# A change to a kernel

A Trainium2 kernel in raw Bass. Each change is traced through the code before it is run; then its result is given, and at the end why.

## The inputs

From the reference program:

~~~python
kernel_name = 'mk_decoder_preln_d2_seqx_r8_2e7b72'
~~~

The reference program's inputs, by name, type and shape:

~~~text
x: float32 [128, 64, 128]
ctx_1024: float32 [128, 64, 128]
mask_BxSxS2_ff0: float32 [128, 64, 64]
L0_attn_Wq: float32 [128, 1024]
L0_attn_Wkv: float32 [128, 128]
L0_attn_Wout: float32 [1024, 128]
L0_attn_bout: float32 [128]
L0_attn_rel_emb: float32 [32, 16]
L0_xattn_Wq: float32 [128, 128]
L0_xattn_bq: float32 [128]
L0_xattn_Wk: float32 [128, 128]
L0_xattn_bk: float32 [128]
L0_xattn_Wv: float32 [128, 128]
L0_xattn_bv: float32 [128]
L0_xattn_Wo: float32 [128, 128]
L0_xattn_bo: float32 [128]
L0_ffn_clip_x: float32 [1]
L0_ffn_clip_down: float32 [1]
L0_ffn_w_gate: float32 [352, 128]
L0_ffn_w_up: float32 [352, 128]
L0_ffn_w_down: float32 [128, 352]
L1_attn_norm1_w: float32 [128]
L1_attn_norm2_w: float32 [128]
L1_attn_g_wq: float32 [128, 128]
L1_attn_g_kv_down: float32 [128, 32]
L1_attn_g_k_up: float32 [32, 32]
L1_attn_g_v_up: float32 [32, 32]
L1_attn_g_wo: float32 [128, 128]
L1_attn_l_wq: float32 [128, 128]
L1_attn_l_wk: float32 [128, 32]
L1_attn_l_wv: float32 [128, 32]
L1_attn_l_wo: float32 [128, 128]
L1_xattn_Wq: float32 [128, 1024]
L1_xattn_bq: float32 [1024]
L1_xattn_Wk: float32 [128, 1024]
L1_xattn_bk: float32 [1024]
L1_xattn_Wv: float32 [128, 1024]
L1_xattn_bv: float32 [1024]
L1_xattn_Wo: float32 [1024, 128]
L1_xattn_bo: float32 [128]
L1_ffn_weight: float32 [128, 128]
L1_ffn_aux_weight1: float32 [128, 128]
L1_ffn_aux_weight2: float32 [128, 128]
L1_ffn_bias: float32 [128]
~~~

## The kernel

This version passes the check below. Parts that the changes do not touch are left out, as marked.

~~~python
from contextlib import ExitStack
import numpy as np
import concourse.bass as bass
from concourse import mybir
F32 = mybir.dt.float32
BF16 = mybir.dt.bfloat16
ALU = mybir.AluOpType
ACT = mybir.ActivationFunctionType
AX = mybir.AxisListType
P = 128
D = 128
S = 64
HEADS = 16
DH = 64
HD = 8
# ... lines 16 to 26 left out
CONSTS = {}
def constants():
    cols, at = [], 0
    def put(name, a):
        nonlocal at
        full = np.zeros((P, a.shape[1]), np.float32)
        full[:a.shape[0]] = a
        CONSTS[name] = (at, a.shape[0], a.shape[1])
        cols.append(full)
        at += a.shape[1]
    put("ident", np.eye(P, dtype=np.float32))
# ... lines 38 to 60 left out
def after(eng, sem, t, back=0, per=1):
    if isinstance(t, int) and t - back < 0:
        return
    eng.wait_ge(sem, (t - back + 1) * per)
def gate(k, eng):
    eng.sem_inc(k["gates"], 1)
def landed(eng, sems, t, s, back=0):
    if isinstance(t, int) and t - back < 0:
        return
    eng.wait_ge(sems[s], (t - s - back) * 8 + 16)
def skewed(eng, n, pieces, unroll=2, whole_blocks=False):
    deepest = max(lag for lag, _ in pieces)
    start = min(-(-(deepest + 4) // unroll) * unroll, n)
    def step(u, parity):
        for lag, piece in pieces:
            t = u - lag
            if not isinstance(t, int) or 0 <= t < n:
                piece(t, (parity - lag) % unroll)
    for u in range(start):
        step(u, u % unroll)
    if start < n:
        if whole_blocks:
            eng.addr_align(256, max_nops=0)
        with eng.Fori(start // unroll, n // unroll) as i:
            for m in range(unroll):
                step(i * unroll + m, m)
    for u in range(n, n + deepest):
        step(u, u % unroll)
def tile_of(tensor, t):
    return tensor[:, t * D:(t + 1) * D] if isinstance(t, int) else tensor[:, bass.ds(t * D, D)]
# ... lines 91 to 95 left out
def const(k, name):
    at, rows, width = CONSTS[name]
    return k["constant"][0:rows, at:at + width]
def allocator(nc, ctx, prefix):
    def sb(name, shape, dt=F32):
        return ctx.enter_context(nc.sbuf_tensor(f"{prefix}_{name}", shape, dt))
    def ps(name, dt=F32):
        return ctx.enter_context(nc.psum_tensor(f"{prefix}_{name}", [P, 2048 // (4 if dt == F32 else 2)], dt))
    def sem(name):
        handle = ctx.enter_context(nc.semaphore(f"{prefix}_{name}"))
        USED.add(handle.num)
        return handle
# ... lines 108 to 121 left out
    sb, _, _ = allocator(k["nc"], res, "late")
# ... lines 123 to 128 left out
def load_late_weights(k, sp, loaded):
    dr = k["dram"]
# ... lines 131 to 134 left out
    for to, frm in parts:
        sp.dma_start(to, frm, allow_slow_non_contiguous=True).then_inc(loaded, 16)
    sp.wait_ge(loaded, 16 * len(parts))
def setup(k, res, first):
    nc, dr = k["nc"], k["dram"]
    sb, _, _ = allocator(nc, res, "w")
    k["constant"] = sb("constant", [P, CW])
    k["X"] = sb("x", [P, k["NT"] * D])
    k["H"] = sb("h", [P, k["NT"] * D])
# ... lines 144 to 173 left out
    with ExitStack() as ctx:
        sb, ps, sem = allocator(nc, ctx, "prep")
# ... lines 176 to 200 left out
        ident = const(k, "ident")
        loads = []
        def load(dst, src):
            loads.append((dst, src))
        load(k["constant"][:, :], dr["constants"])
        load(rel[:, :], dr["L0_attn_rel_emb"])
        load(k["a_wq"][:, :], dr["L0_attn_Wq"])
        for c in range(2):
            load(k["a_wkk"][:, c, :], dr["L0_attn_Wkv"][:, 0:DH])
        load(k["a_wv"][:, :], dr["L0_attn_Wkv"][:, DH:2 * DH])
        load(k["a_wo"][:, :, :], dr["L0_attn_Wout"].rearrange("(c p) n -> p c n", p=P))
        load(xwo[:, :, :], dr["L1_xattn_Wo"].rearrange("(c p) n -> p c n", p=P))
        load(k["l_bias"][:, :], dr["L1_ffn_bias"].rearrange("(p a) -> p a", a=1))
        for n, name in enumerate(("L0_attn_bout", "L0_xattn_bo", "L1_xattn_bo")):
            load(rows[0:1, n, :], dr[name].rearrange("(a n) -> a n", a=1))
        for name, dst in (("L0_xattn_Wq", "cwq"), ("L0_xattn_Wk", "cwk"), ("L0_xattn_Wv", "cwv"),
                          ("L0_xattn_Wo", "cwo"), ("L1_ffn_weight", "lw"),
                          ("L1_ffn_aux_weight1", "la1"), ("L1_ffn_aux_weight2", "la2")):
            load(sq[dst][:, :], dr[name])
        for name, dst in (("L0_xattn_bq", k["c_bq"]), ("L0_xattn_bk", k["c_bk"])):
            load(dst[:, :], dr[name].rearrange("(p a) -> p a", a=1))
        load(cbv[:, :], dr["L0_xattn_bv"].rearrange("(p a) -> p a", a=1))
        for n, name in enumerate(("L0_ffn_clip_x", "L0_ffn_clip_down")):
            load(k["f_clip"][:, n:n + 1], dr[name].rearrange("(a n) -> a n", a=1).to_broadcast([P, 1]))
        for n, name in enumerate(("L0_ffn_w_gate", "L0_ffn_w_up")):
            for c, (f0, fn) in enumerate(FCH):
                load(fw[0:fn, 3 * n + c, 0:D], dr[name][f0:f0 + fn, :])
        load(fw[:, 6, :], dr["L0_ffn_w_down"])
        for n, name in enumerate(("L1_attn_norm1_w", "L1_attn_norm2_w")):
            load(nw[:, n:n + 1], dr[name].rearrange("(p a) -> p a", a=1))
        load(raw_s[0][:, 0:D], dr["L1_attn_g_wq"])
        load(kvd[:, :], dr["L1_attn_g_kv_down"])
        load(kvup[:, 0:32], dr["L1_attn_g_k_up"])
        load(kvup[:, 32:64], dr["L1_attn_g_v_up"])
        load(raw_s[1][:, 0:D], dr["L1_attn_l_wq"])
        load(raw_s[1][:, D:D + 32], dr["L1_attn_l_wk"])
        load(raw_s[1][:, D + 32:D + 64], dr["L1_attn_l_wv"])
        for n, name in enumerate(("L1_attn_g_wo", "L1_attn_l_wo")):
            for pair in range(2):
                for q in range(4):
                    load(k["s_wo"][n][pair * 64 + q * 16:pair * 64 + q * 16 + 16, :],
                         dr[name][pair * 64:pair * 64 + 64, :].rearrange("(g r d) c -> r g d c", g=2, d=HD)[q])
        load(xbv[:, :], dr["L1_xattn_bv"].rearrange("(c p) -> p c", p=P))
        with nc.Block() as block:
            @block.sync
            def _(sp):
                sp.dma_start(*loads[0]).then_inc(first_loaded, 16)
                for to, frm in loads[2::2]:
                    sp.dma_start(to, frm, allow_slow_non_contiguous=True).then_inc(loaded, 16)
                for c0 in range(0, k["NT"], 8):
                    n = min(8, k["NT"] - c0)
                    sp.dma_start(k["X"][:, c0 * D:(c0 + n) * D].rearrange("p (t d) -> p t d", d=D),
                                 dr["x"].rearrange("(t p) d -> p t d", p=P)[:, c0:c0 + n, :]).then_inc(x_loaded, 16)
                sp.wait_ge(loaded, 16 * (len(loads) - 2))
                sp.wait_ge(x_loaded, 16 * -(-k["NT"] // 8))
# ... lines 256 to 271 left out
            def _(pe):
# ... lines 273 to 282 left out
                for n, name in enumerate(("cwq", "cwk", "cwv", "cwo")):
                    pe.transpose(pa[:, n * D:(n + 1) * D], sq[name][:, :], ident)
                pe.transpose(pb[:, 0:D], sq["lw"][:, :], ident)
                pe.transpose(pb[0:32, D:2 * D], kvd[:, :], ident).then_inc(tposed, 1)
# ... lines 287 to 300 left out
                for n in range(6):
                    fn = FCH[n % 3][1]
                    bank = pf if n < 3 else pg
                    pe.transpose(bank[:, (n % 3) * D:(n % 3) * D + fn], fq[0:fn, n, 0:D], ident[0:fn, 0:fn])
                for c, (f0, fn) in enumerate(FCH):
                    pe.transpose(ph[0:fn, c * D:(c + 1) * D], fq[:, 6, f0:f0 + fn], ident)
                pe.matmul(ph[:, 3 * D:4 * D], k["ones"][:, :], fdiag[:, :], start=True, stop=True).then_inc(fT, 1)
            @block.vector
            def _(dve):
# ... lines 310 to 312 left out
                for e in range(2):
                    for n, bank in enumerate((pc, pd)):
                        src = bank[:, :].rearrange("p (j h e) -> p h j e", h=8, e=2)[:, :, :, e]
                        dve.scalar_tensor_tensor(out=k["a_bias"][:, e, :, n * 32:n * 32 + 32], in0=src, scalar=float(DH) ** 0.5,
# ... lines 317 to 354 left out
                dve.tensor_scalar(fdiag[:, :], ident, fscale[:, 6:7], None, ALU.mult).then_inc(fd, 1)
# ... lines 356 to 370 left out
def new_norm(nc, ctx, prefix):
    sb, ps, sem = allocator(nc, ctx, prefix + "n")
    return {"stats": sb("stats", [P, 2, 6]), "mv": sb("mv", [P, 2, 2]), "ve": sb("ve", [P, 2]), "rstd": sb("rstd", [P, 2]),
            "xn": sb("xn", [P, 2, D]), "xT": sb("xT", [P, 2, P]),
            "stats_done": sem("stats"), "mv_done": sem("mean_var"), "ve_done": sem("var_eps"), "rstd_done": sem("rstd"),
            "xn_done": sem("normed"), "xT_psum": sem("xT_psum"), "xT_done": sem("xT")}
def norm_measure(k, norm, dve, src, t, s):
    dve.bn_stats(norm["stats"][:, s, :], src).then_inc(norm["stats_done"], 1)
# ... lines 379 to 388 left out
def norm_apply(norm, dve, src, t, s):
    after(dve, norm["rstd_done"], t)
    after(dve, norm["xT_psum"], t, 2)
    dve.tensor_scalar(norm["xn"][:, s, :], src, norm["mv"][:, s, 0:1], norm["rstd"][:, s:s + 1],
                      ALU.subtract, ALU.mult).then_inc(norm["xn_done"], 1)
def wide_self_attention(k):
    nc, NT, X = k["nc"], k["NT"], k["X"]
    ident = const(k, "ident")
    scale = float(DH) ** -0.5
    with ExitStack() as ctx:
        sb, ps, sem = allocator(nc, ctx, "sa")
        norm = new_norm(nc, ctx, "sa")
# ... lines 401 to 410 left out
        misc = ps("misc")
# ... lines 412 to 415 left out
        q_psum, q_done, kv_psum, k_done, v_done = sem("q_psum"), sem("q"), sem("kv_psum"), sem("k"), sem("v")
# ... lines 417 to 420 left out
        with nc.Block() as block:
            @block.tensor
            def _(pe):
                def turn(t, four):
# ... lines 425 to 427 left out
                    after(pe, v_done, t, 1, per=3)
                    pe.transpose(misc[:, 0:P], norm["xn"][:, s, :], ident).then_inc(norm["xT_psum"], 1)
                def key_value(t, four):
                    s = four % 2
                    xT = norm["xT"]
                    after(pe, norm["xT_done"], t)
                    pe.matmul(misc[:, P:2 * P], k["a_wkk"][:, :, :].rearrange("p a b -> p (a b)"), xT[:, s, :], start=True, stop=True)
                    pe.matmul(misc[:, 2 * P:2 * P + DH], xT[:, s, :], k["a_wv"][:, :], start=True, stop=True).then_inc(kv_psum, 1)
                def queries(t, four):
                    s = four % 2
                    for b in range(2):
# ... lines 439 to 443 left out
                        last.then_inc(q_psum, 1)
                def scores(t, four):
# ... lines 446 to 449 left out
                    for ch in range(8):
                        for e in range(2):
                            for b in range(2):
                                r, i = slice(e * 64, e * 64 + 64), slice(b * 64, b * 64 + 64)
                                last = pe.matmul(qs[e][i, ch * S:(ch + 1) * S], qT[r, s, ch, i], kT[r, s, i], start=True, stop=True)
                    last.then_inc(s_psum, 1)
                def turn_probs(t, four):
                    s = four % 2
                    after(pe, prob_done, t)
                    for e in range(2):
                        after(pe, p_done, t, 1, per=2)
                        for m in range(4):
                            last = pe.transpose(pp[e][:, m * P:(m + 1) * P],
                                                sc[:, s, e, 2 * m:2 * m + 2, :].rearrange("p a b -> p (a b)"), ident)
                        last.then_inc(p_psum, 1)
                def attend(t, four):
                    s = four % 2
                    after(pe, v_done, t, per=3)
# ... lines 468 to 470 left out
                    for b in range(2):
                        for u in range(2):
                            for e in range(2):
                                r = slice(u * 64, u * 64 + 64)
# ... lines 475 to 484 left out
                skewed(pe, NT, [(2, scores), (1, turn), (4, attend), (1, key_value), (1, queries), (3, turn_probs), (4, output)], 4)
            @block.scalar
            def _(act):
                def turned(t, four):
                    s = four % 2
                    after(act, norm["xT_psum"], t)
                    after(act, q_psum, t, 2, per=2)
                    act.activation(norm["xT"][:, s, :], misc[:, 0:P], ACT.Copy).then_inc(norm["xT_done"], 1)
                def key_value(t, four):
# ... lines 494 to 496 left out
                    act.activation(kT[:, s, :], misc[:, P:2 * P], ACT.Copy).then_inc(k_done, 1)
                    after(act, o_psum, t, 4)
                    act.activation(vx[:, four, 0, :], misc[:, 2 * P:2 * P + DH], ACT.Copy).then_inc(v_done, 1)
                    for r in range(2):
                        act.activation(vx[r * 64:r * 64 + 64, four, 1, :], misc[64 - r * 64:128 - r * 64, 2 * P:2 * P + DH],
                                       ACT.Copy).then_inc(v_done, 1)
                def queries(t, four):
                    s = four % 2
                    after(act, s_psum, t, 2)
                    for b in range(2):
                        act.wait_ge(q_psum, t * 2 + b + 1)
                        act.activation(qT[:, s, 4 * b:4 * b + 4, :].rearrange("p c i -> p (c i)"), qs[b][:, :], ACT.Copy).then_inc(q_done, 1)
# ... lines 509 to 512 left out
                def probsT(t, four):
                    s = four % 2
                    after(act, o_psum, t, 2)
                    for e in range(2):
                        act.wait_ge(p_psum, t * 2 + e + 1)
                        act.activation(pt[:, s, e, :, :, :].rearrange("p m b i -> p (m b i)"), pp[e][:, :], ACT.Copy).then_inc(p_done, 1)
                def outT(t, four):
# ... lines 520 to 522 left out
                    for u in range(2):
                        act.activation(oT[:, s, u, :, :].rearrange("p m i -> p (m i)"), oo[u][:, :], ACT.Copy).then_inc(o_done, 1)
                skewed(act, NT, [(1, turned), (4, outT), (1, key_value), (1, queries), (2, exponent), (3, probsT)], 4)
            @block.vector
            def _(dve):
# ... lines 528 to 559 left out
                skewed(dve, NT, [(5, residual), (0, measure), (2, softmax), (0, apply), (4, copy_x), (2, sums)], 4)
            @block.gpsimd
            def _(pool):
                def rsqrt(t, four):
                    norm_rsqrt(k, norm, pool, t, four % 2)
                def normalise(t, four):
                    s = four % 2
                    after(pool, inv_done, t)
                    v = sc[:, s, :, :, :].rearrange("p e c j -> p (e c) j")
                    pool.tensor_tensor(v, v, bcast(rs[:, s, :], 2, S), ALU.mult).then_inc(prob_done, 1)
                skewed(pool, NT, [(0, rsqrt), (2, normalise)], 4)
def wide_cross_attention(k):
    nc, NT, X = k["nc"], k["NT"], k["X"]
    ident = const(k, "ident")
    scale = float(DH) ** -0.5
    with ExitStack() as ctx:
        sb, ps, sem = allocator(nc, ctx, "xa")
        norm = new_norm(nc, ctx, "xa")
        last = new_norm(nc, ctx, "la")
        th = sb("th", [P, 2, P])
# ... lines 580 to 586 stand in the diff
        vx = sb("vx", [P, 4, 2, 4, 2, DH])
        sc = sb("sc", [P, 2, 2, 8, S])
        mx = sb("mx", [P, 2, 16])
        sm = sb("sm", [P, 2, 16])
        rs = sb("rs", [P, 2, 16])
        pt = sb("pt", [P, 2, 2, 4, 2, S])
        oT = sb("oT", [P, 2, 2, 4, P])
        xb = sb("xb", [P, 2, D])
        misc = ps("misc")
        qs = [ps("qs0"), ps("qs1")]
        pp = [ps("pp0"), ps("pp1")]
# ... lines 598 to 604 stand in the diff
        p_psum, p_done, o_psum, o_done = sem("probsT_psum"), sem("probsT"), sem("outT_psum"), sem("outT")
        y_psum, xb_done, x_done = sem("y_psum"), sem("x_plus_bias"), sem("x")
        with nc.Block() as block:
# ... lines 608 to 617 stand in the diff
                    to = to[t * P:(t + 1) * P, :] if isinstance(t, int) else to[bass.ds(t * P, P), :]
                    sp.dma_start(to, out[:, s, :]).then_inc(stored[s], 16)
                skewed(sp, NT, [(0, load), (10, store)])
                for s in range(2):
                    sp.wait_ge(stored[s], 16 * len(range(s, NT, 2)))
            @block.tensor
            def _(pe):
# ... lines 625 to 636 stand in the diff
                    after(pe, last["xT_done"], t, 1)
                    after(pe, tanh_done, t, 2)
                    pe.transpose(misc[:, 2 * P:3 * P], last["xn"][:, s, :], ident).then_inc(last["xT_psum"], 1)
                def product(t, four):
                    s = four % 2
                    after(pe, last["xT_done"], t)
                    after(pe, tanh_done, t, 1)
                    pe.matmul(misc[:, 3 * P:4 * P], k["l_w"][:, :], last["xT"][:, s, :], start=True, stop=True).then_inc(product_psum, 1)
                def turn_back(t, four):
                    s = four % 2
                    after(pe, tanh_done, t)
                    after(pe, out_done, t, 1)
                    pe.wait_ge(x_done, min(t + 5, NT) if isinstance(t, int) else t + 5)
# ... lines 650 to 657 stand in the diff
                            b = (r + order) % 2
                            final = pe.matmul(oo[order][r * 64:r * 64 + 64, :].rearrange("p (m c) -> p m c", m=4),
                                             cT[:, s, b * 64:b * 64 + 64], wv[:, :, r, :], start=True, stop=True)
                        final.then_inc(v_psum, 1)
                def queries(t, four):
                    s = four % 2
                    after(pe, norm["xT_done"], t)
                    for b in range(2):
                        after(pe, shifted, t, 1, per=2)
                        for c in range(4):
                            ch = 4 * b + c
                            final = pe.matmul(qs[b][:, c * P:(c + 1) * P], k["x_wq"][:, ch * P:(ch + 1) * P],
                                             norm["xT"][:, s, :], start=True, stop=True)
# ... lines 671 to 677 stand in the diff
                            ch = 4 * b + c
                            final = pe.matmul(pp[b][:, c * P:(c + 1) * P], k["x_wk"][:, ch * P:(ch + 1) * P],
                                             cT[:, s, :], start=True, stop=True)
                        final.then_inc(k_psum, 1)
                def scores(t, four):
                    s = four % 2
                    after(pe, q_done, t, per=2)
                    after(pe, k_done, t, per=2)
                    gate(k, pe)
                    for ch in range(8):
                        for e in range(2):
                            for b in range(2):
                                r, i = slice(e * 64, e * 64 + 64), slice(b * 64, b * 64 + 64)
                                final = pe.matmul(qs[e][i, ch * S:(ch + 1) * S], qT[r, s, ch, i], kT[r, s, ch, i], start=True, stop=True)
                    final.then_inc(s_psum, 1)
                def turn_probs(t, four):
                    s = four % 2
                    after(pe, prob_done, t)
                    pe.wait_ge(k_done, 2 * (min(t + 2, NT) if isinstance(t, int) else t + 2))
                    for e in range(2):
                        for m in range(4):
                            final = pe.transpose(pp[e][:, m * P:(m + 1) * P],
                                                sc[:, s, e, 2 * m:2 * m + 2, :].rearrange("p a b -> p (a b)"), ident)
                        final.then_inc(p_psum, 1)
                def attend(t, four):
                    s = four % 2
                    after(pe, p_done, t, per=2)
                    pe.wait_ge(v_done, 2 * (min(t + 3, NT) if isinstance(t, int) else t + 3))
                    gate(k, pe)
                    for m in range(4):
                        for b in range(2):
                            for u in range(2):
                                for e in range(2):
                                    r = slice(u * 64, u * 64 + 64)
                                    final = pe.matmul(oo[u][e * 64:e * 64 + 64, (2 * m + b) * S:(2 * m + b + 1) * S],
                                                     vx[r, four, (b + u) % 2, m, e, :], pt[r, s, e, m, b, :], start=True, stop=True)
                    final.then_inc(o_psum, 1)
                def output(t, four):
                    s = four % 2
                    after(pe, o_done, t, per=2)
                    after(pe, x_done, t, 1)
                    after(pe, out_done, t, 6)
                    for n in range(8):
                        final = pe.matmul(yy[:, 0:D], oT[:, s, n % 2, n // 2, :], k["x_wo"][:, n, :], start=(n == 0), stop=(n == 7))
                    final.then_inc(y_psum, 1)
                skewed(pe, NT, [(2, scores), (1, turn), (6, turn_last), (7, product), (3, turn_probs), (1, values), (1, queries), (3, attend),
                                (1, keys), (3, output), (8, turn_back)], 4, whole_blocks=True)
            @block.scalar
# ... lines 726 to 736 stand in the diff
                    after(act, last["xT_psum"], t)
                    after(act, product_psum, t, 1)
                    act.activation(last["xT"][:, s, :], misc[:, 2 * P:3 * P], ACT.Copy).then_inc(last["xT_done"], 1)
                def tanh(t, four):
                    s = four % 2
                    after(act, product_psum, t)
                    after(act, back_psum, t, 2)
                    act.activation(th[:, s, :], misc[:, 3 * P:4 * P], ACT.Tanh, bias=k["l_bias"][:, 0:1]).then_inc(tanh_done, 1)
                def values(t, four):
                    after(act, o_psum, t, 4)
                    for order in range(2):
                        act.wait_ge(v_psum, t * 2 + order + 1)
                        act.activation(vx[:, four, order, :, :, :].rearrange("p m e d -> p (m e d)"), oo[order][:, :], ACT.Copy).then_inc(v_done, 1)
                def exponent(t, four):
                    s = four % 2
                    after(act, shifted, t, per=2)
                    act.activation(sc[:, s, :, :, :], sc[:, s, :, :, :], ACT.Exp, scale=scale).then_inc(exp_done, 1)
                def probsT(t, four):
                    s = four % 2
                    after(act, o_psum, t, 2)
                    for e in range(2):
                        act.wait_ge(p_psum, t * 2 + e + 1)
                        act.activation(pt[:, s, e, :, :, :].rearrange("p m b i -> p (m b i)"), pp[e][:, :], ACT.Copy).then_inc(p_done, 1)
                def outT(t, four):
# ... lines 761 to 763 left out
                    for u in range(2):
                        act.activation(oT[:, s, u, :, :].rearrange("p m i -> p (m i)"), oo[u][:, :], ACT.Copy).then_inc(o_done, 1)
                skewed(act, NT, [(1, turned), (6, turned_last), (7, tanh), (3, probsT), (1, values), (2, exponent), (3, outT)], 4)
            @block.vector
            def _(dve):
# ... lines 769 to 772 left out
                def queries(t, four):
                    s = four % 2
                    after(dve, s_psum, t, 2)
                    for b in range(2):
                        dve.wait_ge(q_psum, t * 2 + b + 1)
                        dve.tensor_tensor(qT[:, s, 4 * b:4 * b + 4, :], qs[b][:, :].rearrange("p (c i) -> p c i", c=4),
                                          bcast(k["x_bq"][:, 4 * b:4 * b + 4], 2, P), ALU.add).then_inc(q_done, 1)
                def keys(t, four):
                    s = four % 2
                    after(dve, s_psum, t, 2)
                    for b in range(2):
                        dve.wait_ge(k_psum, t * 2 + b + 1)
# ... lines 785 to 820 left out
                def finish(t, four):
                    s = four % 2
                    after(dve, back_psum, t)
                    landed(dve, stored, t, s, 2)
                    dve.tensor_tensor(out[:, s, :], yy[:, 2 * P:3 * P], tile_of(X, t), ALU.add).then_inc(out_done, 1)
                skewed(dve, NT, [(4, residual), (9, finish), (2, softmax), (0, measure), (5, measure_last), (3, copy_x), (2, sums),
                                 (1, queries), (0, apply), (5, apply_last), (1, keys)], 4)
            @block.gpsimd
            def _(pool):
# ... lines 830 to 838 left out
                skewed(pool, NT, [(0, rsqrt), (5, rsqrt_last), (2, normalise)], 4)
def narrow_cross_attention(k):
    nc, NT, X = k["nc"], k["NT"], k["X"]
    ident = const(k, "ident")
    quarter = const(k, "head_of_quarter")
    scale = float(HD) ** -0.5
    with ExitStack() as ctx:
        sb, ps, sem = allocator(nc, ctx, "ca")
        norm = new_norm(nc, ctx, "ca")
        cx = sb("cx", [P, 2, D])
        xcT = sb("xcT", [P, 2, 2 * P])
        mask = sb("mask", [P, 2, S])
        qT = sb("qT", [P, 2, P])
        kT = sb("kT", [P, 2, P])
        kz = sb("kz", [P, 2, 4, P])
        vz = sb("vz", [P, 4, 2, 4, 64])
        vo = sb("vo", [P, 2, 32])
        sc = sb("sc", [P, 4, HEADS, S])
        mx = sb("mx", [P, 2, HEADS])
        pt = sb("pt", [P, 2, 8, P])
        rden = sb("rden", [P, 2, P])
        oT = sb("oT", [P, 2, P])
        xb = sb("xb", [P, 2, D])
        off = sb("off", [P, 2])
        m1, m2 = ps("m1"), ps("m2")
        pp = [ps("pp0"), ps("pp1")]
        ss = ctx.enter_context(nc.psum_tensor("ca_ss", [P, 4, 512], F32))
# ... lines 866 to 871 stand in the diff
        v_done, s_psum, biased, max_done, shifted = (sem("v"), sem("scores_psum"), sem("scores"), sem("row_max"), sem("shifted"))
        exp_done, p_psum, p_done, a_psum, inv_done, o_done = (sem("exp"), sem("probsT_psum"), sem("probsT"),
                                                              sem("outT_psum"), sem("inverse"), sem("outT"))
        y_psum, xb_done, x_done, off_done = sem("y_psum"), sem("x_plus_bias"), sem("x"), sem("offset")
        with nc.Block() as block:
            @block.sync
            def _(sp):
                def load(t, s):
                    at = slice(t * P, (t + 1) * P) if isinstance(t, int) else bass.ds(t * P, P)
                    after(sp, xT_psum, t, 2)
# ... lines 882 to 888 stand in the diff
                    s = four % 2
                    after(pe, norm["xn_done"], t)
                    landed(pe, ctx_in, t, s)
                    after(pe, xT_done, t, 1)
                    after(pe, x_done, t, 7)
                    pe.transpose(m1[:, 0:P], norm["xn"][:, s, :], ident).then_inc(norm["xT_psum"], 1)
                    pe.transpose(m1[:, P:2 * P], cx[:, s, :], ident).then_inc(xT_psum, 1)
                def project(t, four):
                    s = four % 2
                    after(pe, xT_done, t)
                    after(pe, q_done, t, 1)
                    after(pe, k_done, t, 1)
                    after(pe, v_done, t, 1, per=4)
                    pe.matmul(m2[:, 0:P], k["c_wq"][:, :], xcT[:, s, 0:P], start=True, stop=True)
                    pe.matmul(m2[:, P:2 * P], k["c_wk"][:, :], xcT[:, s, P:2 * P], start=True, stop=True)
                    pe.matmul(m2[:, 2 * P:3 * P], xcT[:, s, P:2 * P], k["c_wv"][:, :], start=True, stop=True).then_inc(qkv_psum, 1)
                def scores(t, four):
                    s = four % 2
                    after(pe, q_done, t)
# ... lines 908 to 911 left out
                    for g in range(4):
                        for b in range(2):
                            r, i = slice(g * 32, g * 32 + 32), slice(b * 64, b * 64 + 64)
                            last = pe.matmul(ss[i, g, 0:256], qT[r, s, i], kz[r, s, :, i], start=True, stop=True)
                    last.then_inc(s_psum, 1)
                def attend(t, four):
                    s = four % 2
                    after(pe, v_done, t, per=4)
                    after(pe, p_done, t, per=2)
                    after(pe, o_done, t, 1)
                    pe.wait_ge(biased, min(t + 4, NT) * 2 if isinstance(t, int) else (t + 4) * 2)
                    gate(k, pe)
                    for b in range(2):
                        for q in range(2):
                            for c in range(4):
                                i = slice(b * 64, b * 64 + 64)
# ... lines 928 to 934 left out
                def turn_probs(t, four):
                    after(pe, exp_done, t)
                    for b in range(2):
                        after(pe, p_done, t, 1, per=2)
                        for n in range(4):
                            h = 8 * b + 2 * n
                            last = pe.transpose(pp[b][:, n * P:(n + 1) * P],
                                                sc[:, four, h:h + 2, :].rearrange("p a b -> p (a b)"), ident)
                        last.then_inc(p_psum, 1)
                def output(t, four):
                    s = four % 2
                    after(pe, o_done, t)
                    after(pe, x_done, t, 1)
                    pe.wait_ge(xT_done, min(t + 7, NT) if isinstance(t, int) else t + 7)
                    pe.matmul(m1[:, 2 * P:3 * P], oT[:, s, :], k["c_wo"][:, :], start=True, stop=True).then_inc(y_psum, 1)
                pe.wait_ge(zeroed, 2)
                pe.wait_ge(one, 4)
                skewed(pe, NT, [(3, scores), (2, project), (1, turn), (6, attend), (5, turn_probs), (7, output)], 4)
            @block.scalar
            def _(act):
                def turned(t, four):
# ... lines 956 to 961 stand in the diff
                    after(act, qkv_psum, t)
                    after(act, kz_done, t, 2)
                    act.activation(kT[:, s, :], m2[:, P:2 * P], ACT.Identity, bias=k["c_bk"][:, 0:1]).then_inc(k_done, 1)
                    after(act, s_psum, t, 2)
                    act.activation(qT[:, s, :], m2[:, 0:P], ACT.Identity, bias=k["c_bq"][:, 0:1], scale=scale).then_inc(q_done, 1)
                def values(t, four):
                    after(act, a_psum, t, 4)
                    for r in range(2):
                        for b in range(2):
                            act.activation(vz[r * 64:r * 64 + 64, four, b, :, :].rearrange("p c (q w) -> p (c q) w", q=2)[:, :, r * HD:r * HD + HD],
                                           m2[b * 64:b * 64 + 64, 2 * P:3 * P].rearrange("p (n e d) -> p n e d", e=2, d=HD)[:, :, r, :],
                                           ACT.Copy).then_inc(v_done, 1)
                def exponent(t, four):
                    after(act, shifted, t)
                    act.activation(sc[:, four, :, :], sc[:, four, :, :], ACT.Exp).then_inc(exp_done, 1)
                def probsT(t, four):
                    s = four % 2
                    after(act, a_psum, t, 2)
                    for b in range(2):
                        act.wait_ge(p_psum, t * 2 + b + 1)
                        act.activation(pt[:, s, 4 * b:4 * b + 4, :].rearrange("p a b -> p (a b)"), pp[b][:, :], ACT.Copy).then_inc(p_done, 1)
                def apply(t, four):
                    s = four % 2
                    after(act, off_done, t)
                    after(act, norm["xT_psum"], t, 2)
# ... lines 987 to 990 left out
                skewed(act, NT, [(2, queries_keys), (1, turned), (2, values), (4, exponent), (5, probsT), (0, apply)], 4)
            @block.vector
            def _(dve):
# ... lines 994 to 1001 left out
                def softmax(t, four):
                    s = four % 2
                    landed(dve, mask_in, t, s)
# ... lines 1005 to 1028 left out
                for e in range(2):
                    for q in range(2):
                        at = (2 * q + e) * HD
                        dve.memset(vo[e * 64:e * 64 + 64, q, at:at + HD], 1.0).then_inc(one, 1)
                skewed(dve, NT, [(8, residual), (0, measure), (3, softmax), (6, normalise), (0, offset)], 4)
            @block.gpsimd
            def _(pool):
# ... lines 1036 to 1049 left out
                skewed(pool, NT, [(4, shift), (0, rsqrt), (2, blocks), (6, copy_x)], 4)
def ffn(k):
    nc, NT, X, H = k["nc"], k["NT"], k["X"], k["H"]
    ident = const(k, "ident")
    NG = NT // GROUP
    GW = GROUP * P
    with ExitStack() as ctx:
        sb, ps, sem = allocator(nc, ctx, "ff")
        HT = sb("hidden", [P, 3, NT * P])
# ... lines 1059 to 1085 left out
        with nc.Block() as block:
            @block.scalar
            def _(act):
                act.activation(sig[:, :], k["f_clip"][:, :], ACT.Exp, scale=-1.0).then_inc(e_done, 1)
                act.activation(identb[:, :], ident, ACT.Copy)
# ... lines 1091 to 1095 left out
                skewed(act, NG, [(2, apply)], 4)
            @block.vector
            def _(dve):
# ... lines 1099 to 1112 left out
                def largest(g, s):
                    after(dve, normed, g, per=GROUP)
                    cols = slice(g * GW, (g + 1) * GW) if isinstance(g, int) else bass.ds(g * GW, GW)
                    to = xmax[:, g:g + 1] if isinstance(g, int) else xmax[:, bass.ds(g, 1)]
                    dve.tensor_reduce(to, H[:, cols], AX.X, ALU.max, apply_absolute_value=True).then_inc(top_done, 1)
                skewed(dve, NG, [(2, offsets), (0, statistics), (4, largest), (0, mean_variance)], 4)
# ... lines 1119 to 1126 left out
            def _(pool):
# ... lines 1128 to 1134 left out
                skewed(pool, NG, [(0, rsqrt)], 4)
                pool.wait_ge(top_done, NG + 1)
                pool.partition_all_reduce(alltop[:, 0:1], top[:, 0:1], P, bass.bass_isa.ReduceOp.max).then_inc(all_done, 1)
        with ExitStack() as c2:
# ... lines 1139 to 1146 left out
            r1, r2, q_done, t_psum, t_done = sem2("rounded"), sem2("clipped"), sem2("quantised"), sem2("xT_psum"), sem2("xT")
            g_psum, u_psum, s_done, h_done = sem2("gate_psum"), sem2("up_psum"), sem2("silu"), sem2("hidden")
            top2, all2 = sem2("top"), sem2("all_top")
            def group_of(tensor, g):
                return tensor[:, g * GW:(g + 1) * GW] if isinstance(g, int) else tensor[:, bass.ds(g * GW, GW)]
            with nc.Block() as block:
                @block.vector
                def _(dve):
# ... lines 1155 to 1158 left out
                    def hidden(c):
                        f0, fn = FCH[c]
                        def piece(g, s):
                            dve.wait_ge(u_psum, g * 3 + c + 1)
                            dve.wait_ge(s_done, g * 3 + c + 1)
                            cols = slice(g * GW, (g + 1) * GW) if isinstance(g, int) else bass.ds(g * GW, GW)
# ... lines 1165 to 1167 left out
                    def largest(g, s):
                        cols = slice(g * GW, (g + 1) * GW) if isinstance(g, int) else bass.ds(g * GW, GW)
                        at = slice(g, g + 1) if isinstance(g, int) else bass.ds(g, 1)
                        after(dve, h_done, g, per=3)
                        dve.tensor_reduce(amax[:, at, 0:2].rearrange("p g c -> p (g c)"), HT[:, 0:2, cols], AX.X, ALU.max, apply_absolute_value=True)
                        dve.tensor_reduce(amax[0:96, at, 2], HT[0:96, 2, cols], AX.X, ALU.max, apply_absolute_value=True).then_inc(top2, 1)
                    skewed(dve, NG, [(5, hidden(0)), (2, integers), (5, hidden(1)), (5, hidden(2)), (6, largest)], 4)
# ... lines 1175 to 1180 left out
                def _(pool):
# ... lines 1182 to 1185 left out
                    skewed(pool, NG, [(1, clipped)], 4)
                    pool.wait_ge(top2, NG + 1)
                    pool.partition_all_reduce(alltop[:, 1:2], top[:, 1:2], P, bass.bass_isa.ReduceOp.max).then_inc(all2, 1)
                @block.tensor
                def _(pe):
# ... lines 1191 to 1203 left out
                    skewed(pe, NG, [(3, turn), (4, products)], 4)
                @block.scalar
                def _(act):
                    def scaled(g, s):
                        after(act, q_done, g, 4)
                        act.activation(xr[:, s, :], group_of(H, g), ACT.Copy, bias=MAGIC, scale=sinv[:, 0:1]).then_inc(r1, 1)
                    def turned(g, s):
                        after(act, t_psum, g)
                        after(act, u_psum, g, 2, per=3)
                        act.activation(xqT[:, s % 2, :], tp[s % 2][:, 0:GW], ACT.Copy).then_inc(t_done, 1)
# ... lines 1214 to 1218 left out
                    skewed(act, NG, [(3, turned), (0, scaled), (4, silu)], 4)
        with ExitStack() as c3:
# ... lines 1221 to 1226 left out
            with nc.Block() as block:
                @block.vector
                def _(dve):
                    def clip_high(g, s):
                        cols = slice(g * GW, (g + 1) * GW) if isinstance(g, int) else bass.ds(g * GW, GW)
# ... lines 1232 to 1246 left out
                    skewed(dve, NG, [(0, clip_high), (3, scale_down), (0, clip_low), (3, residual_x)])
                @block.scalar
                def _(act):
                    def integers(g, s):
                        after(act, r2, g, per=3)
                        after(act, y_psum, g, 2)
                        for c, (f0, fn) in enumerate(FCH):
                            act.activation(hq[0:fn, s, c, :], hr[0:fn, s, c, :], ACT.Copy, bias=-MAGIC).then_inc(q_done, 1)
                    skewed(act, NG, [(1, integers)])
                @block.tensor
                def _(pe):
# ... lines 1258 to 1265 left out
                    skewed(pe, NG, [(2, down)])
def narrow_self_attention(k, local):
    nc, NT, X, H = k["nc"], k["NT"], k["X"], k["H"]
    ident = const(k, "ident")
# ... lines 1270 to 1275 left out
    with ExitStack() as ctx:
        sb, ps, sem = allocator(nc, ctx, "lo" if local else "gl")
# ... lines 1278 to 1296 left out
        misc, qkv, tq, tk, av, yy = ps("misc"), ps("qkv"), ps("tq"), ps("tk"), ps("av"), ps("yy")
# ... lines 1298 to 1304 left out
        with nc.Block() as block:
            if not local:
                @block.sync
                def _(sp):
                    load_late_weights(k, sp, late_loaded)
            @block.tensor
            def _(pe):
                def turn(t, four):
# ... lines 1313 to 1315 left out
                    pe.transpose(misc[:, 0:P], hn[:, s, :], ident).then_inc(sg["hT_psum"], 1)
# ... lines 1317 to 1323 left out
                def turn_queries_keys(t, four):
# ... lines 1325 to 1328 left out
                    for r in range(4):
                        pe.transpose(tq[0:32, r * P:(r + 1) * P], qn[:, s, r, :, :].rearrange("p g d -> p (g d)"), ident)
                    pe.transpose(tk[0:32, 0:P], kn[:, s, :, :].rearrange("p g d -> p (g d)"), ident).then_inc(sg["qkT_psum"], 1)
# ... lines 1332 to 1352 left out
                def turn_out(t, four):
# ... lines 1354 to 1356 left out
                    pe.transpose(yy[:, 0:P], o[:, s, :, :].rearrange("p h d -> p (h d)"), ident).then_inc(sg["outT_psum"], 1)
# ... lines 1358 to 1363 left out
                skewed(pe, NT, [(4, turn_queries_keys), (6, turn_out), (2, project), (5, attend), (6, output), (1, turn), (4, scores)], 4)
            @block.scalar
            def _(act):
                def turned(t, four):
# ... lines 1368 to 1370 left out
                    act.activation(hT[:, s, :], misc[:, 0:P], ACT.Copy).then_inc(sg["hT"], 1)
                def values(t, four):
# ... lines 1373 to 1375 left out
                    for b in range(2):
                        for e in range(2):
                            act.activation(vz[e * 64:e * 64 + 64, four, :, b, e, 0:HD],
                                           qkv[b * 64:b * 64 + 64, D + 32:D + 64].rearrange("p (n e d) -> p n e d", n=2, e=2)[:, :, e, :],
                                           ACT.Copy).then_inc(sg["v"], 1)
                def queriesT(t, four):
# ... lines 1382 to 1384 left out
                    act.activation(qT[0:32, s, :, :, :].rearrange("p b r i -> p r b i"),
                                   tq[0:32, :].rearrange("p (r b i) -> p r b i", r=4, b=2), ACT.Copy).then_inc(sg["qT"], 1)
                def key_blocks(t, four):
# ... lines 1388 to 1390 left out
                    for g in range(KVG):
                        act.activation(kz[0:32, s, :, g, :], tk[0:32, 0:P].rearrange("p (b j) -> p b j", b=2), ACT.Copy,
# ... lines 1393 to 1400 left out
                def outT(t, four):
                    s = four % 2
                    after(act, sg["outT_psum"], t)
                    act.activation(oT[:, s, :], yy[:, 0:P], ACT.Copy).then_inc(sg["outT"], 1)
                act.wait_ge(sg["ones"], 2)
                skewed(act, NT, [(4, queriesT), (6, outT), (4, key_blocks), (2, values), (1, turned), (4, exponent)], 4)
            @block.vector
            def _(dve):
# ... lines 1409 to 1515 left out
                for n in range(2):
                    for b in range(2):
                        dve.tensor_copy(qT[64:P, n, b, :, :], bcast(ident[64:P, 64:P], 1, 4)).then_inc(sg["masked"], 1)
# ... lines 1519 to 1521 left out
                if local:
                    skewed(dve, NT, [(4, qk_apply), (7, residual), (0, rms_measure), (1, rms_apply), (7, residual_x), (0, rms_mean),
                                     (2, rotate), (0, rms_square), (2, rotate_sum), (0, rms_epsilon), (2, qk_measure),
                                     (5, invert_sums), (2, qk_sum), (5, divide), (2, qk_epsilon)], 4)
                else:
                    skewed(dve, NT, [(6, qk_apply), (9, residual), (0, hidden), (1, normed_hidden), (3, rms_apply), (0, hidden_mean),
                                     (2, rms_measure), (0, hidden_epsilon), (2, rms_mean), (4, rotate), (2, rms_square),
                                     (4, rotate_sum), (2, rms_epsilon), (4, qk_measure), (7, invert_sums), (4, qk_sum),
                                     (7, divide), (4, qk_epsilon)], 4)
            @block.gpsimd
            def _(pool):
                def rsqrt(t, four):
                    s = four % 2
                    after(pool, sg["var_eps"], t)
                    after(pool, sg["hidden"], t, 2)
                    pool.tensor_tensor(rstd[:, s:s + 1], ve[:, s:s + 1], k["neg_half"][:, 0:1], ALU.pow).then_inc(sg["rstd"], 1)
                def rms_rsqrt(t, four):
                    s = four % 2
                    after(pool, sg["rms_ve"], t)
                    after(pool, sg["normed"], t, 2)
                    pool.tensor_tensor(rms[:, s:s + 1], ms[:, s:s + 1], k["neg_half"][:, 0:1], ALU.pow).then_inc(sg["rms"], 1)
                def qk_rsqrt(t, four):
                    s = four % 2
                    after(pool, sg["qk_mse"], t)
                    after(pool, sg["qkn"], t, 2, per=2)
                    pool.tensor_tensor(qk_r[:, s, :], qk_ms[:, s, :], k["neg_half"][:, 0:NQK], ALU.pow).then_inc(sg["qk_r"], 1)
                shift = 0 if local else 2
                front = [] if local else [(0, rsqrt)]
# ... lines 1550 to 1555 stand in the diff
    with ExitStack() as resident:
        with ExitStack() as first:
            setup(k, resident, first)
            clear_semaphores(nc)
            phases[0]()
            clear_semaphores(nc)
        for n, p in enumerate(phases[1:], 1):
            if n == 3:
                late_weights(k, resident)
            p()
            clear_semaphores(nc)
def kernel(**inputs):
    import concourse.bacc as bacc
    from concourse.bass_utils import run_bass_kernel_spmd as run
    nc = bacc.Bacc("TRN2", target_bir_lowering=False, num_devices=1)
    arrays, dram = {}, {}
    for name, a in list(inputs.items()) + [("constants", constants())]:
        a = np.ascontiguousarray(a)
        if a.ndim == 3:
            a = a.reshape(-1, a.shape[-1])
        arrays[f"in_{name}_dram"] = a
        dram["mask" if name.startswith("mask") else name] = nc.dram_tensor(
            f"in_{name}_dram", a.shape, mybir.dt.from_np(a.dtype), kind="ExternalInput").ap()
    shape = inputs["x"].shape
    tokens = shape[0] * shape[1]
    dram["out"] = nc.dram_tensor("out_dram", (tokens, D), F32, kind="ExternalOutput").ap()
    build(nc, dram, tokens // P)
    r = run(nc, [arrays], core_ids=[0])
    return r.results[0]["out_dram"].reshape(shape)
~~~

## The check

Each version is built for the chip and then run in the instruction-level simulator with its race detector on. The run must end, and the outputs must be finite and agree with the reference within bounds. A version can fail by a data race, a semaphore race, a deadlock, NaN or inf, wrong values, a read of memory that it has not written, or a refusal by the build. The simulator fills memory that was never written with NaN and refuses most reads of bytes that still belong to an earlier tile.

## Change 1, to the kernel above

~~~diff
--- before.py
+++ after.py
@@ -580,7 +580,6 @@
         out = sb("out", [P, 2, D])
         product_psum, tanh_done, back_psum, out_done = sem("product_psum"), sem("tanh"), sem("back_psum"), sem("out")
         stored = [sem(f"stored{s}") for s in range(2)]
-        cx = sb("cx", [P, 2, D])
         cT = sb("cT", [P, 2, P])
         qT = sb("qT", [P, 2, 8, P])
         kT = sb("kT", [P, 2, 8, P])
@@ -598,7 +597,6 @@
         oo = [ps("oo0"), ps("oo1")]
         yy = ps("yy")
         ctx_in = [sem(f"ctx_in{s}") for s in range(2)]
-        cT_psum, cT_done = sem("cT_psum"), sem("cT")
         q_psum, q_done, k_psum, k_done, v_psum, v_done = sem("q_psum"), sem("q"), sem("k_psum"), sem("k"), sem("v_psum"), sem("v")
         s_psum, max_done, shifted = sem("scores_psum"), sem("row_max"), sem("shifted")
         exp_done, sum_done, inv_done, prob_done = sem("exp"), sem("row_sum"), sem("inverse"), sem("probs")
@@ -608,10 +606,10 @@
             @block.sync
             def _(sp):
                 def load(t, s):
-                    after(sp, cT_psum, t, 2)
-                    src = k["dram"]["ctx_1024"]
-                    src = src[t * P:(t + 1) * P, :] if isinstance(t, int) else src[bass.ds(t * P, P), :]
-                    sp.dma_start(cx[:, s, :], src).then_inc(ctx_in[s], 16)
+                    after(sp, k_psum, t, 2, per=2)
+                    after(sp, v_psum, t, 2, per=2)
+                    at = slice(t * P, (t + 1) * P) if isinstance(t, int) else bass.ds(t * P, P)
+                    sp.dma_start(cT[:, s, :], k["ctxT"][at, :]).then_inc(ctx_in[s], 16)
                 def store(t, s):
                     after(sp, out_done, t)
                     to = k["dram"]["out"]
@@ -625,12 +623,10 @@
                 def turn(t, four):
                     s = four % 2
                     after(pe, norm["xn_done"], t)
-                    landed(pe, ctx_in, t, s)
                     after(pe, norm["xT_done"], t, 1)
                     after(pe, last["xT_done"], t, 6)
                     after(pe, tanh_done, t, 7)
                     pe.transpose(misc[:, 0:P], norm["xn"][:, s, :], ident).then_inc(norm["xT_psum"], 1)
-                    pe.transpose(misc[:, P:2 * P], cx[:, s, :], ident).then_inc(cT_psum, 1)
                 def turn_last(t, four):
                     s = four % 2
                     after(pe, last["xn_done"], t)
@@ -650,8 +646,9 @@
                     pe.transpose(yy[:, 2 * P:3 * P], th[:, s, :], ident).then_inc(back_psum, 1)
                 def values(t, four):
                     s = four % 2
-                    after(pe, cT_done, t)
+                    landed(pe, ctx_in, t, s)
                     after(pe, o_done, t, 3, per=2)
+                    after(pe, v_done, t, 1, per=2)
                     wv = k["x_wv"][:, :].rearrange("p (m u c) -> p m u c", m=4, u=2)
                     for order in range(2):
                         for r in range(2):
@@ -671,7 +668,7 @@
                         final.then_inc(q_psum, 1)
                 def keys(t, four):
                     s = four % 2
-                    after(pe, cT_done, t)
+                    landed(pe, ctx_in, t, s)
                     for b in range(2):
                         after(pe, p_done, t, 2, per=2)
                         for c in range(4):
@@ -726,11 +723,10 @@
             def _(act):
                 def turned(t, four):
                     s = four % 2
-                    after(act, cT_psum, t)
+                    after(act, norm["xT_psum"], t)
                     after(act, last["xT_psum"], t, 5)
                     after(act, product_psum, t, 6)
-                    after(act, k_psum, t, 2, per=2)
-                    act.activation(cT[:, s, :], misc[:, P:2 * P], ACT.Copy).then_inc(cT_done, 1)
+                    after(act, q_psum, t, 2, per=2)
                     act.activation(norm["xT"][:, s, :], misc[:, 0:P], ACT.Copy).then_inc(norm["xT_done"], 1)
                 def turned_last(t, four):
                     s = four % 2
@@ -866,6 +862,7 @@
         num, den = ss[:, 0, 256:384], ss[:, 0, 384:512]
         ctx_in = [sem(f"ctx_in{s}") for s in range(2)]
         mask_in = [sem(f"mask_in{s}") for s in range(2)]
+        kept = [sem(f"kept{s}") for s in range(2)]
         zeroed, one = sem("zeroed"), sem("ones")
         xT_psum, xT_done, qkv_psum, q_done, k_done, kz_done = (sem("xcT_psum"), sem("xcT"), sem("qkv_psum"), sem("q"),
                                                                sem("k"), sem("k_blocks"))
@@ -882,7 +879,13 @@
                     sp.dma_start(cx[:, s, :], k["dram"]["ctx_1024"][at, :]).then_inc(ctx_in[s], 16)
                     after(sp, biased, t, 2, per=2)
                     sp.dma_start(mask[:, s, :], k["dram"]["mask"][at, :]).then_inc(mask_in[s], 16)
-                skewed(sp, NT, [(0, load)])
+                def keep(t, s):
+                    at = slice(t * P, (t + 1) * P) if isinstance(t, int) else bass.ds(t * P, P)
+                    after(sp, xT_done, t)
+                    sp.dma_start(k["ctxT"][at, :], xcT[:, s, P:2 * P]).then_inc(kept[s], 16)
+                skewed(sp, NT, [(2, keep), (0, load)])
+                for s in range(2):
+                    sp.wait_ge(kept[s], 16 * len(range(s, NT, 2)))
             @block.tensor
             def _(pe):
                 def turn(t, four):
@@ -956,6 +959,7 @@
                     s = four % 2
                     after(act, xT_psum, t)
                     after(act, qkv_psum, t, 2)
+                    landed(act, kept, t, s, 2)
                     act.activation(xcT[:, s, :], m1[:, 0:2 * P], ACT.Copy).then_inc(xT_done, 1)
                 def queries_keys(t, four):
                     s = four % 2
@@ -1550,6 +1554,7 @@
                 skewed(pool, NT, front + [(shift, rms_rsqrt), (2 + shift, qk_rsqrt)], 4)
 def build(nc, dram, tiles):
     k = {"nc": nc, "dram": dram, "NT": tiles}
+    k["ctxT"] = nc.dram_tensor("ctxT_kept", (tiles * P, D), F32, kind="Internal").ap()
     phases = [lambda: wide_self_attention(k), lambda: narrow_cross_attention(k), lambda: ffn(k),
               lambda: narrow_self_attention(k, 0), lambda: narrow_self_attention(k, 1),
               lambda: wide_cross_attention(k)]
~~~

### Trace

1. Hunks in order.
- Wide cross: `cx` removed, and the semaphores `cT_psum` and `cT_done` removed.
- Wide `load`: waits on `k_psum` and `v_psum` back 2, then DMAs `k["ctxT"]` straight into `cT[:, s, :]`, incrementing `ctx_in[s]`.
- PE `turn`: loses the `ctx_in` wait and the transpose into `misc[:, P:2P]`.
- PE `values`: waits `ctx_in` instead of `cT_done`, plus a new `v_done` back 1. PE `keys`: waits `ctx_in`.
- ACT `turned`: waits `xT_psum` and `q_psum` back 2; the cT copy is gone.
- Narrow cross: new `kept[2]`, new SP piece `keep` at lag 2, a tail wait, and a new ACT wait in `turned`.
- `build`: new DRAM tensor `ctxT`, (tiles*P, D), fp32.

2. Contents of `ctxT`. The narrow `turned` copies `m1[:, 0:2 * P]` into `xcT[:, s, :]`, and `m1[:, P:2P]` is the transpose of `cx`, itself rows t*P.. of `ctx_1024`. So `xcT[:, s, P:2P]` is [feature, token] of tile t. It is stored at rows t*P..t*P+127 and reloaded from the same rows. The removed wide path made the same fp32 transpose of the same rows of the same tensor. Values match, and every tile 0..NT-1 is kept, so no DRAM row is read unwritten.

3. Is `keep` ordered after its source? `after(sp, xT_done, t)` waits for t+1, and ACT increments once per tile with the copy. Slot: SP unroll is 2, so `(parity - 2) % 2` is the parity of t; ACT uses `four % 2`, the same. Both sides are SBUF/DRAM with 128 partitions and 512-byte rows, legal from SP.

4. May ACT overwrite `xcT[s]` while the DMA still reads it? `landed(act, kept, t, s, 2)`: t=2,s=0 waits 16; t=3,s=1 waits 16; t=4 waits 32; t=13,s=1 waits 96, the sixth keep of slot 1 (t=11). That is exact. Can two keeps share `kept[s]` in flight? keep(2) needs `xT_done` 3, which needs `kept[0]` at 16. So only one is in flight per semaphore, which is what the Trainium skill asks for in its DMA page, since only the full 16 means landed.

5. Does the new ACT wait close a cycle? turned(t) needs keep(t-2), at SP step t. Before it on SP comes load(t-1), whose mask part waits biased(t-3).
- biased(t-3) is DVE step t; it needs scores(t-3), PE step t, whose q and k come from ACT step t-1. ACT's turned(t) is in step t+1.
- Earlier on PE, output(t-8) in step t-1 waits `xT_done` of t-1 tiles, i.e. tile t-2, from ACT step t-1. attend(t-7) in that step waits biased through t-4.
- DVE residual(t-8), in step t, needs that output. Nothing there needs turned(t).
- load(t) also follows keep(t-2), which needs only turned(t-2), already fed by load(t-2).

The old queue already made load(t) wait on biased(t-3). Some omitted lines of softmax and blocks sit in this chain, but the printed lags leave it a step behind turned(t).

6. Tail: SP waits 16*len(range(s, NT, 2)) on each `kept`, before the Block ends and before `clear_semaphores`. The wide phase is four phases later. Its DRAM reads are therefore after all writes have landed, and no increment is outstanding at a clear.

7. Wide `cT` slot reuse. Readers are PE `values` and `keys`. `v_psum` and `k_psum` each rise 2 per tile; load(2) waits both at 2, load(3) both at 4. The last matmul of each `order`/`b` carries the increment and PE matmuls complete in order, so all reads of t-2 are done. On the read side, `landed(pe, ctx_in, t, s)`: t=0 waits 16, t=3,s=1 waits 32. load(t+2) cannot be issued before keys(t), so counts never mix.

8. Cycle in wide? load(t) at SP step t needs keys(t-2), PE step t-1. values(t) is PE step t+1. SP also has store(t-11) before load(t), needing finish(t-11), DVE step t-2, needing turn_back(t-11) at PE step t-3. Both are earlier than values(t). `turn_probs` waits k_done through tile t'+1, and `keys` for it ran one PE step before. `attend` waits v_done through t'+2, whose `values` is earlier in the same PE step. No cycle.

9. What did `cT_done` give `values` implicitly? It meant ACT had reached turned(t), hence values(t-1) had read `oo`. For t=1, attend does not exist yet, so nothing else would order values(1) against ACT reading `oo` for tile 0. The new `after(pe, v_done, t, 1, per=2)` waits 2 at t=1 and 4 at t=2: closed. The `outT` read is attend(t-3), covered by `o_done` back 3.

10. Does `keys` lose protection of `pp`? keys(1) must follow DVE's reading of keys(0). PE step 2 begins with scores(0), which waits `k_done` 2; in general scores(t-1) precedes keys(t). The turn_probs(t-2) contents are read by ACT, and `after(pe, p_done, t, 2, per=2)` covers them.

11. ACT `turned`: `norm["xT"]` slot reader is queries(t-2) alone; `q_psum` back 2 per 2 waits 2 at t=2. The old `k_psum` wait covered this only by PE order, so the replacement is direct. `xT_psum` is incremented by the transpose being read.

12. Bank `misc`: can PE write while ACT reads? The PSUM page of the Trainium skill makes a same bank and quadrant overlap an error, disjoint columns included. turned(t) still waits turn_last(t-5) and product(t-6), the other PE writes of that step; the next turn waits `xT_done` back 1, `last["xT_done"]` back 6, `tanh_done` back 7. For t=8: turn(8) needs xT(7), last xT(2), tanh(1), exactly the ACT reads of the previous step. The removed transpose was one writer fewer.

13. Leftover names: printed uses of `cT_psum`, `cT_done` and the wide `cx` are all removed. DVE and Pool lines left out cannot be inspected. SBUF shrinks by 1 KiB per partition; two semaphores are added in one phase and two removed in another. The Trainium skill does not say anything about `kind="Internal"`, but the call has the form of the other DRAM tensors.

14. Weighing: no fault was found. The riskiest new access is the `keep` DMA reading `xcT` under ACT's next write, closed by `landed(act, kept, t, s, 2)`; next is `values` on `oo` at t=1 and 2, closed by the added `v_done` wait. The forecast is a pass.

Verdict before the run: it passes the check (chance of passing: 90 in 100).

### Result

The version passed the check. It also gave the right result on a Trainium2 chip.

## Why change 1 passed

A near version failed with a data race:

~~~text
PsumBankConflict: PSUM bank conflict (core 0): PE WRITE(xa_oo0) and the earlier Activation READ(xa_oo0) both use PSUM bank 5, partitions 0-31, and nothing orders them: the earlier instruction is Activation instruction #3360 and engine PE is only synchronized with Activation instructions through #3359.
Prior Instruction I-13900 : ACT Activation wait:S[xa_v_psum]>=1 out=[dt.float32@xa_vx_set:[[4096, 128], [1, 512]]] in=[dt.float32@xa_oo0_set:[[512, 128], [1, 512]], 0, 1, 0] func=ActivationFunctionType.Copy  update:S[xa_v]++1
[cut]
~~~

From that version to this one:

~~~diff
--- before.py
+++ after.py
@@ -649,4 +649,5 @@
                     landed(pe, ctx_in, t, s)
                     after(pe, o_done, t, 3, per=2)
+                    after(pe, v_done, t, 1, per=2)
                     wv = k["x_wv"][:, :].rearrange("p (m u c) -> p m u c", m=4, u=2)
                     for order in range(2):
~~~

The weakest place is the reuse of `oo` by PE `values`. It used to wait `after(pe, cT_done, t)`. ACT raised that count in `turned(t)`, which follows the copies of `values(t-1)` out of `oo` in ACT order, so the wait also guarded the bank. `landed(pe, ctx_in, t, s)` proves only that the DMA filled `cT`.

At t=1 little else helps. `turn(1)` waits for `xT_done` of tile 0, which precedes ACT's `values(0)` copies. `queries(1)`, which waits for `xT_done` of tile 1, comes after `values` in the PE list. `after(pe, o_done, t, 3, per=2)` returns without waiting, and no `attend` has run.

The near version lacks only `after(pe, v_done, t, 1, per=2)`. Its message names the PE write of `xa_oo0` against the ACT read that waits `S[xa_v_psum]>=1`, the `order` 0 copy of tile 0. That copy is #3360, while PE is synchronized only through #3359. With the line, `values(1)` waits for `v_done` at 2, both copies of tile 0.

The rule comes from the message and from the Trainium skill's PSUM page: accesses by two engines to one bank and quadrant must be ordered.

The trace in hindsight. The forecast was right. Step 9 decided it: it saw that `cT_done` had implicitly ordered `oo`, picked t=1 as the exposed tile, and closed it with the added `v_done` wait, at 2. The near version's message confirms that tile and bank. At t=2 `turn_probs(0)` already gives the order: it needs `exponent(0)`, which follows ACT's `values(1)`, so the line is decisive at t=1.

Step 5 rested partly on left-out softmax and blocks lines, and step 13 left the DVE and Pool lines and `kind="Internal"` open. The pass settles that the build accepts the tensor and that this run does not deadlock. The chip result shows a right output for the passing version; no chip run of the near version is shown.

To carry over. When a change replaces a compute engine's "operand ready" wait with a DMA wait, list what else that engine had finished by then, and check each PSUM bank it reads for an order that still holds on the earliest tiles of a skewed pipeline.
